# A change to a kernel

A Trainium2 kernel in raw Bass. Each change is traced through the code before it is run; then its result is given, and at the end why.

## The inputs

The reference program's inputs, by name, type and shape:

~~~text
x: float32 [6250, 64]
src: int32 [200000]
dst: int32 [200000]
edge_attr_32: float32 [200000, 32]
edge_type_4: int32 [200000]
L0_gnn_W: float32 [4, 64, 64]
L0_gnn_b: float32 [4, 64]
L0_gnn_w_ih: float32 [192, 64]
L0_gnn_w_hh: float32 [192, 64]
L0_gnn_b_ih: float32 [192]
L0_gnn_b_hh: float32 [192]
L1_gnn_W: float32 [64, 64]
L1_gnn_a: float32 [1, 128]
L3_gnn_u: float32 [16, 1]
L3_gnn_W1: float32 [97, 128]
L3_gnn_b1: float32 [128]
L3_gnn_W2: float32 [128, 64]
L3_gnn_b2: float32 [64]
~~~

## The kernel

This version passes the check below. Parts that the changes do not touch are left out, as marked.

~~~python
import concourse.bass as bass
from concourse import mybir
from contextlib import ExitStack
from itertools import count
F32 = mybir.dt.float32
BF16 = mybir.dt.bfloat16
F16 = mybir.dt.float16
F32R = mybir.dt.float32r
I32 = mybir.dt.int32
U16 = mybir.dt.uint16
U8 = mybir.dt.uint8
ALU = mybir.AluOpType
ACT = mybir.ActivationFunctionType
AX = mybir.AxisListType
P = 128
N = 6250
NB = 49
NP = NB * P
# ... lines 19 to 29 left out
SW = 2048
# ... lines 31 to 37 left out
MARK = 1 << 29
# ... lines 39 to 45 left out
SEG = 256
NSG = SW // SEG
LIVE = -(-E // SW)
NX = -(-LIVE * NSG // P)
# ... lines 50 to 61 left out
LOT = 7
NL = NB // LOT
HALF = 25 * P
SPEC = 24
QW = 1568
# ... lines 67 to 150 left out
TURNS, COMPARED, LAST = handed_over()
def build(nc, x, src, dst, attr, etype, W0, b0, wih, whh, bih, bhh, W1g, a1, u3, W13, b13, W23, b23, out):
# ... lines 153 to 171 left out
    def sb(st, name, shape, dt=F32):
        return st.enter_context(nc.sbuf_tensor(f"{name}_{next(made)}", shape, dt))
    ps_all = top.enter_context(nc.psum_tensor("ps_all", [P, 8 * 512], F32))
    def bank(b, n=1):
        return ps_all[:, b * 512:(b + n) * 512]
    def along(ap, n):
        p, k = ap.shape
        return ap.rearrange("p (k a) -> p k a", a=1).broadcast_to((p, k, n))
    def across(ap, k):
        p, n = ap.shape
        return ap.rearrange("p (a n) -> p a n", a=1).broadcast_to((p, k, n))
# ... lines 183 to 200 left out
    with top:
# ... lines 202 to 212 left out
        key2_d = nc.dram_tensor("key2_d", (P * SW,), I32).ap()
        exF_d = nc.dram_tensor("exF_d", (3, NSG, P), F32).ap()
        exT_d = nc.dram_tensor("exT_d", (XR,), I32).ap()
# ... lines 216 to 221 left out
        ident = sb(top, "ident", [P, P])
        tri = sb(top, "tri", [P, P])
        ones = sb(top, "ones", [P, P])
# ... lines 225 to 227 left out
        endI = sb(top, "endI", [P, NB], I32)
        rowI = sb(top, "rowI", [P, NB], I32)
        cross = sb(top, "cross", [P, NB])
        ex = {n: sb(top, "ex_" + n, [P, NSG]) for n in ("src", "dst", "type", "cnt")}
        X = sb(top, "X", [P, NB, D])
        core = ExitStack()
        G = sb(core, "G", [P, NP])
        with Phase() as ph:
            t = "g_"
            s_ld = sems(ph, *(t + f"piece{k}" for k in range(4)))
            s_cx = sems(ph, t + "compared0", t + "compared1")
            s_pt = sems(ph, t + "keysturned0", t + "keysturned1")
            s_ye = sems(ph, t + "partners0", t + "partners1")
            (s_c, s_z, s_zt, s_in, s_keys, s_v, s_pl, s_ix0, s_ct0, s_ixp, s_ctp, s_ix, s_ct, s_wz, s_xl, s_wl, s_tp, s_wt,
             s_var, s_dev, s_f, s_tr, s_cp, s_zero, s_zx) = sems(ph, *(t + n for n in (
                 "const", "cleared", "zerotile", "edges", "keys", "dve", "nextkeys", "places", "counts", "placesturned",
                 "countsturned", "placed", "counted", "rawclear", "features", "weights", "weightsturned", "weightsset",
# ... lines 245 to 263 left out
            idxT = sb(ph, "idxT", [P, SW], I32)
            cT = sb(ph, "cT", [P, SW], U8)
            one8 = sb(ph, "one8", [P, 1], U8)
            eid = sb(ph, "eid", [P, EC], I32)
# ... lines 268 to 277 left out
            MK = [flat[:, 512 + k * (QW // 4):512 + (k + 1) * (QW // 4)].bitcast(U8) for k in range(2)]
            r32 = flat[:, 4 * GW + 5 * P + NX * D:4 * GW + 5 * P + NX * D + KT * D]
            idxF = idxT[:, :].bitcast(F32)
            tt = [idxF[:, k * GW:(k + 1) * GW] for k in range(2)]
            nn = [idxF[:, (2 + k) * GW:(3 + k) * GW] for k in range(2)]
            Wg = [sb(ph, f"Wg{h}", [P, 4 * D]) for h in range(2)]
            Wt = [sb(ph, f"Wt{h}", [P, KT * D]) for h in range(2)]
            biasB = sb(ph, "biasB", [P, KT * D])
            gb = sb(ph, "gb", [P, 4])
            brow = sb(ph, "brow", [1, 6 * D])
            small = [sb(ph, n, [P, NB]) for n in ("m1", "v1", "sd")]
            nx = sb(ph, "nx", [P, 1])
            six = sb(ph, "six", [P, 1])
            sgn = sb(ph, "sgn", [P, 2])
            e8 = {n: sb(ph, "e_" + n, [P, NSG]) for n in ("key", "dead", "full", "lo", "hi", "q", "r", "a", "b", "ok")}
            e1 = {n: sb(ph, "e_" + n, [P, 1]) for n in ("a", "b", "raw", "first", "sum", "now")}
            i8 = {n: sb(ph, "i_" + n, [P, NSG], I32) for n in ("a", "b", "src", "at", "place", "msg")}
            i1 = {n: sb(ph, "j_" + n, [P, 1], I32) for n in ("a", "b", "to", "spare")}
            exT = sb(ph, "exT", [P, NX], I32)
            edge = sb(ph, "edge", [P, NB], I32)
            below = sb(ph, "below", [P, NB])
            need = sb(ph, "need", [1, NB], I32)
            exC = sb(ph, "exC", [P, NX])
# ... lines 301 to 305 left out
            srcI, dstI, etI, t1, t2 = (slot(k, LC, I32) for k in range(5))
            same, runs = slot(5, SW + 1), slot(6, SW)
# ... lines 308 to 312 left out
            Xb = [R1[:, k * SW:(k + 1) * SW] for k in range(2)]
            yb = R1[:, 2 * SW:2 * SW + 1024]
# ... lines 315 to 320 left out
            accs = bank(0, 7).rearrange("p (b n) -> p b n", b=7)
            psT = bank(7)[:, 0:KT * D]
            psE = [bank(k)[:, 0:KT * D] for k in range(2)]
# ... lines 324 to 326 left out
            def turned(b, h):
                return bank(4 * b + 2 * h, 2)
# ... lines 329 to 334 left out
                    eng.wait_ge(s_us, n - 5)
            def rz_of(st, j):
                if j % 3 < 2:
                    return RZ[j % 3]
                free = ring[:, (PPS * (st + 1) - 2) % 6, :].bitcast(F32)
                return free[:, 0:2 * GW].rearrange("p (k n) -> p k n", k=2)
            def contracted(st, eng):
# ... lines 342 to 347 stand in the diff
                pool.memset(ones[:, :], 1.0).then_inc(s_z, 1)
                pool.iota(iota[:, :], [[1, P]], base=0, channel_multiplier=0,
                          allow_small_or_imprecise_dtypes=True).then_inc(s_c, 1)
                pool.iota(six[:, :], [[1, 1]], base=0, channel_multiplier=1,
                          allow_small_or_imprecise_dtypes=True).then_inc(s_c, 1)
                pool.wait_ge(s_z, 2)
                pool.affine_select(out=ident[:, :], in_=ident[:, :], compare_op=ALU.not_equal, fill=1.0, base=0,
                                   pattern=[[-1, P]], channel_multiplier=1).then_inc(s_c, 1)
                pool.affine_select(out=tri[:, :], in_=ones[:, :], compare_op=ALU.is_gt, fill=0.0, base=0,
                                   pattern=[[1, P]], channel_multiplier=-1).then_inc(s_c, 1)
                pool.iota(idxT[:, :], [[1, SW]], base=0, channel_multiplier=SW).then_inc(s_c, 1)
# ... lines 359 to 362 left out
                def extra_placed():
                    pool.wait_ge(s_exo, 1)
                    pool.wait_ge(s_zx, 16 * 4)
                    for j in range(NSG):
                        pool.indirect_dma_start(ext_d, bass.IndirectOffsetOnAxis(i8["place"][:, j:j + 1], 0),
                                                one8[:, :], None).then_inc(s_xs, 16)
                def gathered(st):
                    if st == 0:
                        pool.wait_ge(s_ext, 32)
                    n = NB * (st + 1)
                    for k in range(3):
                        pool.wait_ge(s_td[k], 16 * ((n + 2 - k) // 3))
# ... lines 375 to 385 stand in the diff
                    col = a * P + g
                    pool.indirect_dma_start(mat_d, bass.IndirectOffsetOnAxis(idxT[:, col:col + 1], 0),
                                            cT[:, col:col + 1], None).then_inc(s_sc[g % 8], 16)
                    if k == EXTRA_GROUP * GC:
                        extra_placed()
                        gathered(0)
                last = NGC - 1
                pool.wait_ge(s_sc[last % 8], sum(16 * (min(NCOL, (x + 1) * GC) - x * GC) for x in range(last % 8, NGC, 8)))
                pool.sem_inc(s_done, 1)
# ... lines 395 to 399 left out
                for n in range(NS):
# ... lines 401 to 411 left out
                    if 0 <= j < NSG:
# ... lines 413 to 430 left out
                pool.wait_ge(s_cw, 32 * NSG)
            @block.sync
            def _(sp):
                cut = 112
                for tile, a in ((srcI, src), (dstI, dst), (etI, etype)):
                    for lo, hi in ((0, cut), (cut, LP)):
                        sp.dma_start(tile[lo:hi, :], a[lo * LC:hi * LC].rearrange("(p c) -> p c", c=LC)).then_inc(s_in, 16)
# ... lines 438 to 443 left out
                for k in range(4):
                    lo, hi = k * 2 * NP, min((k + 1) * 2 * NP, NX * NP)
                    sp.dma_start(wide[:, lo:hi], z8[:, 0:hi - lo]).then_inc(s_zx, 16)
# ... lines 447 to 451 left out
                for st in range(STEPS):
                    for c in walk(st):
# ... lines 454 to 458 left out
                        for k in range(pieces(c)):
# ... lines 460 to 462 left out
                            if st == 0 and c == NB and k == 0:
                                sp.wait_ge(s_xs, 16 * NSG)
# ... lines 465 to 478 left out
            def _(pe):
                def sorting(n):
                    for t in range(ROUNDS):
                        for h in range(2):
                            at, cur = TURNS[t][h]
                            pe.wait_ge(s_cx[n], at)
                            to = turned(t % 2, h)
                            for a in range(8):
                                col = (8 * h + a) * P
                                mm = pe.transpose(to[:, a * P:(a + 1) * P], Xb[cur][:, col:col + P], ident[:, :])
# ... lines 489 to 501 stand in the diff
                    pe.transpose(psw[:, k, :], raw8[:, k, :], ident[:, :])
                pe.matmul(bank(6)[0:1, 64:64 + NB], ones[:, 0:1], below[:, :], start=True, stop=True)
                one = ones[0:1, 0:1]
                for rows in (slice(0, D), slice(D, 2 * D)):
                    for c, parts in enumerate(((0, 3), (1, 4), (2,), (5,))):
                        for n, r in enumerate(parts):
                            mm = pe.matmul(bank(6)[rows, c:c + 1], brow[:, r * D:(r + 1) * D], one, start=n == 0,
# ... lines 509 to 511 left out
                pst = [bank(2 + 2 * k, 2).rearrange("p (k m) -> p k m", k=8) for k in range(2)]
                for i in range(NL):
                    if i >= 2:
                        pe.wait_ge(s_cp, i - 1)
                    for k in range(LOT):
                        mm = pe.transpose(pst[i % 2][:, k, :], S[:, i * LOT + k, :], ident[:, :])
# ... lines 518 to 521 left out
                def product(c, to):
                    at = slice(c * P, (c + 1) * P)
# ... lines 524 to 528 left out
                def pair(n, lhsT, j, first):
                    for h in range(2):
                        mm = pe.matmul(accs[h * D:(h + 1) * D, j, 0:GW], lhsT,
                                       ring[:, n % 6, h * HQ + j * GW:h * HQ + (j + 1) * GW], start=first, stop=True,
# ... lines 533 to 559 left out
                def gates(st):
                    for j in range(NG):
# ... lines 562 to 569 left out
                        for k in range(4):
                            for h in range(2):
                                rows = slice(D, P) if h == 0 else slice(0, D)
                                mm = pe.matmul(bank(4 * (j % 2) + k)[rows, 0:GW], Wg[h][:, k * D:(k + 1) * D],
# ... lines 574 to 599 left out
            def _(act):
                def sorting(n):
                    for t in range(ROUNDS):
                        k = 12 + t // 2
                        for h in range(2):
                            act.wait_ge(s_pt[n], 2 * t + h + 1)
                            v, y = turned(t % 2, h), yb[:, h * 512:(h + 1) * 512]
                            if t % 2 == 0 and k < LEVELS:
# ... lines 608 to 610 left out
                                act.activation(y[:, :, 0, :], v[:, :, 0, 1, :], ACT.Copy, scale=-1.0)
                                act.activation(y[:, :, 1, :], v[:, :, 1, 1, :], ACT.Copy).then_inc(s_ye[n], 1)
                            else:
                                v = v.rearrange("p (o t d) -> p o t d", t=2, d=D)
                                y = y.rearrange("p (o d) -> p o d", d=D)
                                act.activation(y, v[:, :, 1, :], ACT.Copy,
# ... lines 617 to 624 left out
                        (raw8[:, 4, D:2 * D], W0v[0:P, :]), (raw8[:, 5, D:2 * D], W0v[P:2 * P, :]),
                        (raw8[:, 6, 0:D], W0v[0:P, :]), (raw8[:, 7, 0:D], W0v[P:2 * P, :]),
                        (brow[:, 0:3 * D], bih.rearrange("(a n) -> a n", a=1)),
                        (brow[:, 3 * D:6 * D], bhh.rearrange("(a n) -> a n", a=1))):
                    act.dma_start(dst_ap, src_ap).then_inc(s_wl, 16)
                act.dma_start(biasB[:, :], b0.rearrange("(a k) h -> a (k h)", a=1).broadcast_to((P, KT * D))).then_inc(s_xl, 16)
                act.wait_ge(s_keys, 1)
                for tile, rows in node_rows(Xin, x):
                    act.dma_start(tile, rows).then_inc(s_xl, 16)
# ... lines 634 to 641 stand in the diff
                    act.dma_start(exF_d[k, :, :].rearrange("j p -> p j"), ex[n][:, :],
                                  allow_slow_non_contiguous=True).then_inc(s_exl, 16)
                act.dma_start(exT_d[0:live].rearrange("(j p) -> p j", p=LIVE), i8["msg"][0:LIVE, :],
                              allow_slow_non_contiguous=True).then_inc(s_exl, 16)
                act.dma_start(exC_d[0:live].rearrange("(j p) -> p j", p=LIVE), ex["cnt"][0:LIVE, :],
                              allow_slow_non_contiguous=True).then_inc(s_exl, 16)
                act.dma_start(exT_d[live:XR].rearrange("(p a) -> p a", a=1), e1["now"][0:over, :].bitcast(I32),
                              allow_slow_non_contiguous=True).then_inc(s_exl, 16)
                act.dma_start(exC_d[live:XR].rearrange("(p a) -> p a", a=1), e1["now"][0:over, :],
                              allow_slow_non_contiguous=True).then_inc(s_exl, 16)
                act.dma_start(csum_d[NP * NP:NP * NP + P, :], e1["now"][:, :]).then_inc(s_exl, 16)
                act.wait_ge(s_exl, 16 * 8)
                act.dma_start(exT[:, :], exT_d.rearrange("(g r) -> r g", r=P), allow_slow_non_contiguous=True).then_inc(s_ext, 16)
                act.dma_start(exC[:, :], exC_d.rearrange("(g r) -> r g", r=P), allow_slow_non_contiguous=True).then_inc(s_ext, 16)
                norm_act(act, lnT, s_var, s_dev)
                for i in range(NL):
                    act.wait_ge(s_tr, i + 1)
                    ps = bank(2 + 2 * (i % 2), 2)[:, 0:LOT * P]
                    lo, hi = i * LOT * P, (i + 1) * LOT * P
                    mid = min(max(HQ, lo), hi)
                    for rows, a, b in ((slice(D, P), lo, mid), (slice(0, D), mid, hi)):
                        if b > a:
                            cp = act.activation(G[rows, a:b], ps[rows, a - lo:b - lo], ACT.Copy)
                    cp.then_inc(s_cp, 1)
                sorting(1)
                act.wait_ge(s_cx[1], COMPARED)
                act.dma_start(key2_d.rearrange("(p c) -> p c", p=P), Xb[LAST].bitcast(I32)).then_inc(s_k2o, 16)
# ... lines 669 to 671 left out
                act.dma_start(srcK[1:P, 0:1], srcK[0:P - 1, EC:EC + 1], allow_slow_non_contiguous=True).then_inc(s_k2s, 16)
# ... lines 673 to 678 left out
                def upto(last):
                    nonlocal converted
                    while converted <= last:
                        n = converted
                        if WIDENED[n][0] == "act":
# ... lines 684 to 686 left out
                            act.activation(to[:, 0, :], two[:, 0, :], ACT.Copy)
                            act.activation(to[:, 1, :], two[:, 1, :], ACT.Copy).then_inc(s_cva, 1)
                        converted += 1
                def sums_out(c, lo, hi):
                    for o in range(lo, hi):
                        n = c * NQ + o
                        own, to = all4[:, o * QW:(o + 1) * QW], MK[o % 2] if c < NB - 1 else MKlast
# ... lines 694 to 701 left out
                        act.activation(to, own, ACT.Sign).then_inc(s_mk, 1)
# ... lines 703 to 715 left out
                def stored(n):
# ... lines 717 to 725 left out
                    if part == 0 and j < NSG:
                        if j:
                            act.wait_ge(s_cv, j)
                        act.dma_start(exB, exF_d[:, j, :].rearrange("(a k) n -> a k n", a=1).broadcast_to((P, 3, P))).then_inc(s_exb, 16)
                def grown(st):
# ... lines 731 to 734 left out
                    for j in range(NG):
                        act.activation(G[0:D, j * GW:(j + 1) * GW], accs[0:D, j, 0:GW], ACT.Copy).then_inc(s_eva, 1)
                    def sigmoids(j):
# ... lines 738 to 740 left out
                        for k in range(2):
                            sg = act.activation(rz_of(st, j)[:, k, :], bank(4 * (j % 2) + k)[:, 0:GW], ACT.Sigmoid,
# ... lines 743 to 776 left out
            def _(dve):
                link = Chain(dve, s_v)
                def sorting(n):
                    done, at, cur = 0, [0, 0], [0, 0]
                    def half(buf, h):
                        return Xb[buf][:, h * 1024:(h + 1) * 1024]
                    def ended(ins, halves):
                        nonlocal done
                        done += 1
                        ins.then_inc(s_cx[n], 1)
                        for h in halves:
                            at[h], cur[h] = done, 1 - cur[h]
                    def ready(h):
                        if at[h]:
                            dve.wait_ge(s_cx[n], at[h])
# ... lines 792 to 810 left out
                    def whole_stage():
                        for h in range(2):
                            ready(h)
                        a, b = (Xb[k].rearrange("p (t d) -> p t d", t=2) for k in (cur[0], 1 - cur[0]))
# ... lines 815 to 862 left out
                    assert done == COMPARED and cur == [LAST, LAST]
                    dve.wait_ge(s_cx[n], COMPARED)
                def odd_negated():
                    odd = Xb[0].rearrange("p (c t) -> p c t", t=2)[:, :, 1]
                    link(dve.tensor_scalar(odd, odd, -1.0, None, ALU.mult))
                dve.memset(zt, 0.0).then_inc(s_zt, 1)
                link(dve.memset(Xb[0], PAD))
# ... lines 870 to 874 left out
                link(dve.memset(nx[:, :], -1.0))
                dve.wait_ge(s_c, 5)
                link(dve.tensor_scalar(idxT[:, :], idxT[:, :], TRASH | MARK, None, ALU.bitwise_or))
                link(dve.tensor_copy(i1["a"][:, :], six[:, :]))
                link(dve.tensor_scalar(i1["b"][:, :], i1["a"][:, :], 1, None, ALU.bitwise_and))
# ... lines 880 to 883 left out
                link(dve.tensor_scalar(edge[:, :], iota[:, 0:NB], float(CB), float(CB), ALU.mult, ALU.add))
                link(dve.tensor_scalar(edge[:, :], edge[:, :], 16, MARK, ALU.logical_shift_left, ALU.bitwise_or))
                v = slice(0, LP)
                dve.wait_ge(s_in, 96)
                link(dve.tensor_scalar(t1[v, :], srcI[v, :], 1, None, ALU.bitwise_and))
                link(dve.tensor_scalar(srcI[v, :], srcI[v, :], 1, None, ALU.arith_shift_right))
                link(dve.scalar_tensor_tensor(srcI[v, :], t1[v, :], float(HQ), srcI[v, :], ALU.mult, ALU.add))
                link(dve.scalar_tensor_tensor(t1[v, :], etI[v, :], float(NP), dstI[v, :], ALU.mult, ALU.add))
                link(dve.tensor_scalar(t2[v, :], t1[v, :], 9, None, ALU.arith_shift_right))
                dve.tensor_scalar(t1[v, :], t1[v, :], 511, MARK, ALU.bitwise_and, ALU.bitwise_or)
                link(dve.scalar_tensor_tensor(t2[v, :], srcI[v, :], float(CB), t2[v, :], ALU.mult, ALU.add))
                link(dve.tensor_scalar(t2[v, :], t2[v, :], 9, None, ALU.logical_shift_left))
                link(dve.tensor_tensor(Xb[0].bitcast(I32)[v, 0:LC], t1[v, :], t2[v, :], ALU.bitwise_or))
# ... lines 897 to 924 stand in the diff
                dve.tensor_scalar(i["a"], keyI, 9, None, ALU.logical_shift_right)
                link(dve.tensor_scalar(i["b"], keyI, 511, None, ALU.bitwise_and))
                link(dve.tensor_scalar(i["a"], i["a"], (1 << 19) - 1, None, ALU.bitwise_and))
                link(dve.tensor_scalar(e["ok"], ex["cnt"][:, :], 0.0, None, ALU.is_gt))
                dve.tensor_copy(e["hi"], i["a"])
                link(dve.tensor_copy(e["lo"], i["b"]))
                dve.tensor_tensor(e["hi"], e["hi"], e["ok"], ALU.mult)
                link(dve.tensor_tensor(e["lo"], e["lo"], e["ok"], ALU.mult))
                link(dve.tensor_scalar(i["a"], e["hi"], 1.0 / CB, None, ALU.mult))
                link(dve.tensor_copy(e["q"], i["a"]))
                link(dve.scalar_tensor_tensor(e["r"], e["q"], -float(CB), e["hi"], ALU.mult, ALU.add))
                dve.tensor_scalar(e["a"], e["r"], 0.0, None, ALU.is_lt)
                link(dve.tensor_scalar(e["b"], e["r"], float(CB), None, ALU.is_ge))
                link(dve.tensor_tensor(e["q"], e["q"], e["a"], ALU.subtract))
                link(dve.tensor_tensor(ex["src"][:, :], e["q"], e["b"], ALU.add))
                link(dve.scalar_tensor_tensor(e["r"], ex["src"][:, :], -float(CB), e["hi"], ALU.mult, ALU.add))
                link(dve.scalar_tensor_tensor(e["r"], e["r"], 512.0, e["lo"], ALU.mult, ALU.add))
                link(dve.tensor_scalar(ex["type"][:, :], e["r"], float(NP), None, ALU.is_ge))
                for k in range(2, KT):
                    link(dve.tensor_scalar(e["a"], e["r"], float(k * NP), None, ALU.is_ge))
                    link(dve.tensor_tensor(ex["type"][:, :], ex["type"][:, :], e["a"], ALU.add))
                link(dve.scalar_tensor_tensor(ex["dst"][:, :], ex["type"][:, :], -float(NP), e["r"], ALU.mult, ALU.add))
                dve.tensor_copy(i["src"], ex["src"][:, :])
                link(dve.tensor_copy(i["b"], ex["dst"][:, :]))
                link(dve.tensor_scalar(i["a"], i["b"], 1, None, ALU.bitwise_and))
                link(dve.tensor_scalar(i["b"], i["b"], 1, None, ALU.arith_shift_right))
                link(dve.scalar_tensor_tensor(i["b"], i["a"], float(HQ), i["b"], ALU.mult, ALU.add))
                link(dve.tensor_scalar(i["a"], i["b"], 7, None, ALU.arith_shift_right))
                dve.tensor_scalar(i["b"], i["b"], P - 1, None, ALU.bitwise_and)
                link(dve.scalar_tensor_tensor(i["at"], i["src"], float(NB), i["a"], ALU.mult, ALU.add))
                link(dve.tensor_scalar(i["at"], i["at"], 7, None, ALU.logical_shift_left))
                link(dve.tensor_tensor(i["at"], i["at"], i["b"], ALU.bitwise_or))
                dve.scalar_tensor_tensor(i["msg"], ex["src"][:, :], float(KT), ex["type"][:, :], ALU.mult, ALU.add)
                dve.tensor_scalar(e["a"], iota[:, 0:NSG], float(LIVE), six[:, 0:1], ALU.mult, ALU.add)
                link(dve.tensor_scalar(e["b"], iota[:, 0:NSG], float(P), six[:, 0:1], ALU.mult, ALU.add))
                link(dve.scalar_tensor_tensor(e["a"], e["a"], float(NP), ex["dst"][:, :], ALU.mult, ALU.add))
                link(dve.tensor_scalar(e["b"], e["b"], float(APART), float(XR * NP), ALU.mult, ALU.add))
                link(dve.tensor_tensor(e["a"], e["a"], e["b"], ALU.subtract))
                link(dve.tensor_tensor(e["a"], e["a"], e["ok"], ALU.mult))
# ... lines 964 to 970 stand in the diff
                dve.sem_inc(s_f, 1)
                dve.wait_ge(s_tp, 1)
                psw = bank(0, 2).rearrange("p (k m) -> p k m", k=8)
                for h in range(2):
                    dve.tensor_copy(Wg[h][:, :].rearrange("p (k m) -> p k m", k=2), psw[:, 2 * h:2 * h + 2, :])
                    dve.tensor_scalar(Wt[h][:, :].rearrange("p (k m) -> p k m", k=2), psw[:, 4 + 2 * h:6 + 2 * h, :], UNIT, None, ALU.mult)
                dve.tensor_scalar(need[:, :], bank(6)[0:1, 64:64 + NB], 1.0, None, ALU.max)
                link(dve.tensor_copy(gb[:, :], bank(6)[:, 0:4]))
                dve.sem_inc(s_wt, 1)
                link(dve.tensor_scalar(biasB[:, :], biasB[:, :], UNIT, None, ALU.mult))
                link(dve.memset(Xb[0], PAD))
                link(dve.tensor_scalar(t1[v, :], srcI[v, :], float(OFF), None, ALU.add))
                link(dve.tensor_scalar(t1[v, :], t1[v, :], SIZE_BITS, None, ALU.logical_shift_left))
                dve.wait_ge(s_c, 6)
                link(dve.tensor_tensor(Xb[0].bitcast(I32)[v, 0:LC], t1[v, :], etI[v, :], ALU.bitwise_or))
                odd_negated()
                sorting(1)
                spare = slot(0, EC, I32)
# ... lines 989 to 991 left out
                link(dve.tensor_scalar(eid[:, :], eid[:, :], (1 << SIZE_BITS) - 1, None, ALU.bitwise_and))
                link(dve.tensor_scalar(eid[:, :], eid[:, :], float(E - 1), None, ALU.min))
                dve.sem_inc(s_eid, 1)
                dve.sem_inc(s_k2, 1)
# ... lines 996 to 998 left out
                link(dve.tensor_tensor(whole[:, :], srcK[:, EC:EC + 1], srcK[:, 0:1], ALU.is_equal))
                converted = 0
                def upto(last):
                    nonlocal converted
                    while converted <= last:
                        n = converted
                        if WIDENED[n][0] == "dve":
                            widen_ready(dve, n)
                            two, to = raw[:, n % 4, :].bitcast(U16), ring[:, n % 6, :].bitcast(U16)
                            for lo, hi in ((0, QW), (QW, HQ)):
                                dve.tensor_scalar(to[:, lo:hi], two[:, lo:hi], 255, None, ALU.bitwise_and)
                                sh = dve.tensor_scalar(to[:, HQ + lo:HQ + hi], two[:, lo:hi], 8, None, ALU.logical_shift_right)
                            sh.then_inc(s_cvd, 1)
                        converted += 1
                def message(st, c):
                    b = NB * st + c
                    to, own = T3[b % 3], t32[:, b % 3, :]
                    r3, t3 = (z.rearrange("p (k m) -> p k m", k=KT) for z in (r32, own))
# ... lines 1017 to 1021 left out
                    dve.tensor_tensor(own, psT, biasB[:, :], ALU.add).then_inc(s_tc, 1)
# ... lines 1023 to 1036 left out
                def added(c):
# ... lines 1038 to 1041 left out
                    parts = [slice(o * QW // 2, (o + 1) * QW // 2) for o in range(2 * NQ)]
# ... lines 1043 to 1055 left out
                    dve.sem_inc(s_base, 1)
                    if c == NB - 1:
                        return
                    for o in range(NQ):
# ... lines 1060 to 1062 left out
                        for h in range(4):
                            at = slice(o * QW + h * sumW, o * QW + (h + 1) * sumW)
# ... lines 1065 to 1088 left out
                def scanned(n, q):
                    own = slab[n % 2]
                    if q == 0:
                        dve.wait_ge(s_at[n % 2], 16 * SLAB * (n // 2 + 1))
                        link(dve.tensor_tensor(keep[:, :], srcK[:, n * SLAB + 1:(n + 1) * SLAB + 1], srcK[:, n * SLAB:(n + 1) * SLAB],
                                               ALU.is_equal))
                        link(dve.tensor_scalar(keepM[:, :], keep[:, :], 2.0, 1.0, ALU.mult, ALU.subtract))
                        link(dve.tensor_scalar(keepM[:, :], keepM[:, :], BIG, None, ALU.mult))
                    for f in range(q * FA // 2, (q + 1) * FA // 2):
                        dve.tensor_tensor_scan(own[:, :, FA + f], keepM[:, :], own[:, :, f], state[:, FA + f:FA + f + 1],
                                               ALU.min, ALU.max)
                        sc = dve.tensor_tensor_scan(own[:, :, f], keep[:, :], own[:, :, f], state[:, f:f + 1], ALU.mult, ALU.add)
                    if q == 1:
                        link(sc)
                        link(dve.tensor_copy(state[:, :], own[:, SLAB - 1, :]))
                        dve.sem_inc(s_su, 1)
                        j, part = divmod(n, 2)
                        if part == 1 and j < NSG:
                            fixed(j)
                def fixed(j):
                    one = {n: a[:, :] for n, a in e1.items()}
                    own = {n: a[:, j:j + 1] for n, a in ex.items()}
                    dve.wait_ge(s_exb, 16 * (j + 1))
                    dve.wait_ge(s_cg, 16 * (j + 1))
                    dve.tensor_copy(i1["to"][:, :], i1["spare"][:, :])
                    link(dve.tensor_scalar(eq, exB[:, 0, :], own["src"], None, ALU.is_equal))
                    link(dve.scalar_tensor_tensor(eq2, exB[:, 1, :], own["dst"], eq, ALU.is_equal, ALU.mult))
# ... lines 1116 to 1118 left out
                    link(dve.scalar_tensor_tensor(eq2, iota[:, :], six[:, 0:1], eq, ALU.is_lt, ALU.mult,
                                                  accum_out=one["first"]))
                    dve.tensor_scalar(one["a"], one["first"], 0.0, None, ALU.is_equal)
                    link(dve.tensor_scalar(one["b"], own["cnt"], 0.0, None, ALU.is_gt))
# ... lines 1123 to 1125 left out
                    dve.sem_inc(s_cv, 1)
                def grown(st):
# ... lines 1128 to 1138 left out
                    def after(j):
# ... lines 1140 to 1148 left out
                        dve.sem_inc(s_h, 1)
# ... lines 1150 to 1179 left out
        with Phase() as ph:
# ... lines 1181 to 1199 left out
            def _(pe):
# ... lines 1201 to 1206 left out
                pe.matmul(psn[:, 128:128 + NB], ones[:, :], cn_src[:, :], start=True, stop=True).then_inc(s_pre, 1)
# ... lines 1208 to 1214 left out
            def _(dve):
# ... lines 1216 to 1218 left out
                dve.sem_inc(s_c, 1)
# ... lines 1220 to 1229 left out
                dve.sem_inc(s_hot, 1)
                dve.wait_ge(s_pe, 1)
                link(dve.tensor_tensor(cn_src[:, :], psn[:, 0:NB], cn_src[:, :], ALU.add))
                dve.sem_inc(s_hot, 1)
                dve.wait_ge(s_ld, 16 * 5)
                for g in range(13):
                    lo, hi = g * 4, min(g * 4 + 4, NB)
# ... lines 1237 to 1262 left out
        with ExitStack() as late:
            H = sb(late, "H", [P, NB, D])
            a_s = sb(late, "a_s", [P, 2, NB])
            with Phase() as ph:
# ... lines 1267 to 1270 left out
                S = sb(ph, "S", [P, NB, 2 * D])
# ... lines 1272 to 1307 left out
                def _(pe):
                    pe.wait_ge(s_tail, 1)
                    pe.transpose(pc[0:2 * FA, 0:P], state[:, :], ident[:, :])
                    pe.transpose(pc[0:2 * FA, P:2 * P], contE[:, :], ident[:, :]).then_inc(s_turn, 1)
                    pe.wait_ge(s_ld, 32)
                    pe.transpose(psw[:, 0:P], raw[:, :], ident[:, :])
                    pe.matmul(psw[:, 128:128 + 2 * D], ones[0:1, :], ar[:, :], start=True, stop=True).then_inc(s_tp, 1)
                    pe.wait_ge(s_w, 1)
                    pe.wait_ge(s_in, 1)
                    for i in range(NL):
# ... lines 1318 to 1328 left out
                        if i == 1:
                            pe.wait_ge(s_rows, 1)
                            pe.transpose(pc[:, 2 * P:2 * P + 2 * FA], carryR[:, 0:P],
                                         ident[0:2 * FA, 0:2 * FA]).then_inc(s_back, 1)
                    pe.wait_ge(s_dt, 1)
                    pe.transpose(psw[0:NB, 0:P], a_s[:, 1, :], ident[:, :]).then_inc(s_row, 1)
                @block.scalar
                def _(act):
                    norm_act(act, tiles, s_var, s_dev)
                    for i in range(NL):
# ... lines 1339 to 1341 left out
                        act.activation(stT[:, i % 2, :, :], pst[i % 2][:, 0:LOT, :], ACT.Copy).then_inc(s_c, 1)
                @block.vector
                def _(dve):
                    link = Chain(dve, s_v)
                    dve.tensor_copy(contE[:, :], whole[:, 0:1].broadcast_to((P, 2 * FA))).then_inc(s_tail, 1)
                    norm_dve(dve, link, X[:, :, :], S[:, :, D:2 * D], tiles, s_var, s_dev)
                    dve.sem_inc(s_in, 1)
# ... lines 1349 to 1361 left out
                    dve.sem_inc(s_rows, 1)
# ... lines 1363 to 1373 left out
                    dve.sem_inc(s_dt, 1)
# ... lines 1375 to 1381 left out
                    dve.sem_inc(s_cut, 1)
# ... lines 1383 to 1414 left out
            with Phase() as ph:
# ... lines 1416 to 1418 left out
                (s_rd, s_one, s_clr, s_v, s_b, s_r, s_u, s_e, s_pr, s_hd, s_mm, s_m, s_x, s_o, s_tn, s_on, s_lk, s_last) = sems(
# ... lines 1420 to 1452 left out
                def _(sp):
                    sp.dma_start(ad[:, :], dot_d.rearrange("(a n) -> a n", a=1).broadcast_to((P, NP))).then_inc(s_rd, 16)
# ... lines 1455 to 1465 left out
                    for s in range(NB):
                        if s + 2 < NB:
                            sp.wait_ge(s_b, s + 1)
# ... lines 1469 to 1472 left out
                def _(dve):
# ... lines 1474 to 1483 left out
                    def largest(s):
# ... lines 1485 to 1492 left out
                        dve.scalar_tensor_tensor(bias[s % 2][:, :], a_s[:, 0, s:s + 1], 0.2, lk[:, :], ALU.mult,
                                                 ALU.add).then_inc(s_b, 1)
# ... lines 1495 to 1521 left out
                def _(act):
                    def positive(n):
                        s, k = divmod(n, NU)
                        if k == 0:
                            act.wait_ge(s_b, s + 1)
# ... lines 1527 to 1552 left out
                def _(pe):
# ... lines 1554 to 1556 left out
                    pe.matmul(bank(7), ones3[0:3, :], ad3[0:3, 0:512], start=True, stop=True).then_inc(s_clr, 1)
# ... lines 1558 to 1581 left out
            with Phase() as ph:
# ... lines 1583 to 1652 left out
                def _(sp):
                    for u, (h, kind, s) in enumerate(units):
# ... lines 1655 to 1659 left out
                        else:
                            hi = min((h + 1) * HALF, NP)
                            sp.dma_start(C[u % NC][:, 0:hi - h * HALF], base_d[s * P:(s + 1) * P, h * HALF:hi]).then_inc(s_ld[u % NC], 16)
# ... lines 1663 to 1672 left out
                def _(dve):
# ... lines 1674 to 1687 left out
                    def nodes_in(g, lo, v):
# ... lines 1689 to 1692 left out
                        dve.sem_inc(s_on, 1)
                    norm_dve(dve, link, X[:, :, :], F[:, :, :], tiles, s_var, s_dev)
                    dve.sem_inc(s_fd, 1)
# ... lines 1696 to 1699 left out
                    for i in range(len(units)):
# ... lines 1701 to 1704 left out
                        elif i == 9:
                            dve.wait_ge(s_bt, 1)
                            dve.tensor_copy(b1c[:, :], psm[:, 0:1])
                            dve.tensor_copy(b2b[:, :], psm[:, 8:8 + D]).then_inc(s_b, 1)
                            dve.wait_ge(s_b, 1)
# ... lines 1710 to 1739 left out
                        elif i == NU + 7:
                            link(dve.tensor_tensor(sg[:, :, 2 * FA:K3], sg[:, :, 0:FA], along(rc[:, :], FA), ALU.mult))
                            dve.sem_inc(s_f3, 1)
# ... lines 1743 to 1747 left out
                        if part == 2 and 0 <= n < NM:
# ... lines 1749 to 1751 left out
                            if n == 6:
                                dve.wait_ge(s_x, n + 1)
                                dve.sem_inc(s_sum, 1)
# ... lines 1755 to 1758 left out
                    dve.sem_inc(s_sum, 1)
                @block.scalar
                def _(act):
                    act.dma_start(exI[:, :], exT_d.rearrange("(g r) -> r g", r=P), allow_slow_non_contiguous=True).then_inc(s_exl, 16)
                    act.dma_start(exN[:, :], exC_d.rearrange("(g r) -> r g", r=P), allow_slow_non_contiguous=True).then_inc(s_exl, 16)
                    norm_act(act, tiles, s_var, s_dev)
                    def widen(u):
# ... lines 1766 to 1772 left out
                        if kind == "block":
                            n = sum(k for _, k in BANKS[h])
                            act.activation(to[:, 0:n].bitcast(F32R), C[u % NC][:, 0:n].bitcast(U16), ACT.Copy).then_inc(s_wa, 1)
                            return
                        two = C[u % NC][:, :].bitcast(U8)[:, 0:NP].rearrange("p (n t) -> p t n", t=2)
                        if h == 0:
                            act.activation(to[:, 0:HQ].bitcast(F32R), two[:, 0, :], ACT.Copy)
                            act.activation(to[:, HQ:HALF].bitcast(F32R), two[:, 1, 0:HALF - HQ], ACT.Copy).then_inc(s_wa, 1)
                        else:
                            act.activation(to[:, 0:NP - HALF].bitcast(F32R), two[:, 1, HALF - HQ:HQ], ACT.Copy).then_inc(s_wa, 1)
# ... lines 1783 to 1786 left out
                    for i in range(len(units)):
                        widen(i + AHEAD)
                        if i == NU - 1:
                            act.wait_ge(s_us, NU)
                            for j in (0, 2, 4, 6):
                                at, n = BANKS[0][j]
                                act.activation(O[:, at:at + n], accs[:, j, 0:n], ACT.Copy).then_inc(s_c, 1)
                        n, part = divmod(i - FROM, 3)
                        if 0 <= n < NM and part == 0:
                            act.wait_ge(s_t, n + 1)
                            act.activation(stT[:, 0:many(n), :], wide[0:K3, 0:many(n), :], ACT.Copy).then_inc(s_c, 1)
# ... lines 1798 to 1801 left out
                    for j in range(6):
                        at, n = BANKS[1][j]
                        act.activation(O[:, at:at + n], accs[:, j, 0:n], ACT.Copy).then_inc(s_c, 1)
                @block.tensor
                def _(pe):
# ... lines 1807 to 1835 left out
                    for u, (h, kind, s) in enumerate(units):
                        if u == SOON:
                            pe.wait_ge(s_f, 2)
                        if u == 8:
# ... lines 1840 to 1842 left out
                            pe.matmul(psm[:, 8:8 + D], ones[0:1, :], b2r[:, :], start=True, stop=True).then_inc(s_bt, 1)
# ... lines 1844 to 1858 left out
                        if 0 <= g < 7:
                            if g == 0:
                                pe.wait_ge(s_c, 4)
                                pe.wait_ge(s_b, 1)
# ... lines 1863 to 1886 left out
~~~

## The check

Each version is built for the chip and then run in the instruction-level simulator with its race detector on. The run must end, and the outputs must be finite and agree with the reference within bounds. A version can fail by a data race, a semaphore race, a deadlock, NaN or inf, wrong values, a read of memory that it has not written, or a refusal by the build. The simulator fills memory that was never written with NaN and refuses most reads of bytes that still belong to an earlier tile.

## Change 1, to the kernel above

~~~diff
--- before.py
+++ after.py
@@ -342,6 +342,10 @@
                 eng.wait_ge(s_us, PPS * (st + 1))
             def block_of(st, c):
                 return BPS * (st - 1) + c
+            def placed_in(j):
+                return bank(j % 4)[:, j // 4 * SEG:(j // 4 + 1) * SEG]
+            def counted_in(j):
+                return bank(4 + j % 4)[:, j // 4 * SEG:(j // 4 + 1) * SEG]
             @block.gpsimd
             def _(pool):
                 pool.memset(ident[:, :], 0.0).then_inc(s_z, 1)
@@ -375,11 +379,12 @@
                     for g in range(NX):
                         pool.indirect_dma_start(te[:, g, :], None, msg_d,
                                                 bass.IndirectOffsetOnAxis(exT[:, g:g + 1], 0)).then_inc(s_te, 16)
-                pool.wait_ge(s_ix, 1)
-                pool.wait_ge(s_ct, 1)
                 pool.wait_ge(s_zero, 16 * NB * 2)
                 for k in range(NCOL):
                     g, a = divmod(k, GC)
+                    if g == 0 and a % 2 == 0:
+                        pool.wait_ge(s_ix, a // 2 + 1)
+                        pool.wait_ge(s_ct, a // 2 + 1)
                     if a == GC // 2 and g:
                         pool.wait_ge(s_sc[(g - 1) % 8], 16 * GC * ((g - 1) // 8 + 1))
                         pool.sem_inc(s_done, 1)
@@ -489,13 +494,17 @@
                             mm.then_inc(s_pt[n], 1)
                 pe.wait_ge(s_c, 5)
                 sorting(0)
-                for b, tile, s_a, s_b in ((0, Xb[LAST], s_ix0, s_ixp), (1, runs, s_ct0, s_ctp)):
-                    pe.wait_ge(s_a, 1)
-                    for a in range(16):
-                        mm = pe.transpose(bank(4 * b, 4)[:, a * P:(a + 1) * P], tile[:, a * P:(a + 1) * P], ident[:, :])
-                    mm.then_inc(s_b, 1)
-                pe.wait_ge(s_ix, 1)
-                pe.wait_ge(s_ct, 1)
+                for j in range(NSG):
+                    pe.wait_ge(s_ix0, j + 1)
+                    if j >= 4:
+                        pe.wait_ge(s_ix, j - 3)
+                        pe.wait_ge(s_ct, j - 3)
+                    for to, tile, s_b in ((placed_in(j), Xb[LAST], s_ixp), (counted_in(j), runs, s_ctp)):
+                        for a in range(2):
+                            mm = pe.transpose(to[:, a * P:(a + 1) * P], tile[:, j * SEG + a * P:j * SEG + (a + 1) * P], ident[:, :])
+                        mm.then_inc(s_b, 1)
+                pe.wait_ge(s_ix, NSG)
+                pe.wait_ge(s_ct, NSG)
                 pe.wait_ge(s_wl, 16 * 14)
                 psw = bank(0, 2).rearrange("p (k m) -> p k m", k=8)
                 for k in range(8):
@@ -634,8 +643,9 @@
                 sorting(0)
                 act.wait_ge(s_cx[0], COMPARED)
                 act.dma_start(nx[0:P - 1, :], Xb[LAST][1:P, 0:1], allow_slow_non_contiguous=True).then_inc(s_pl, 16)
-                act.wait_ge(s_ctp, 1)
-                act.activation(cT[:, :], bank(4, 4), ACT.Copy).then_inc(s_ct, 1)
+                for j in range(NSG):
+                    act.wait_ge(s_ctp, j + 1)
+                    act.activation(cT[:, j * SEG:(j + 1) * SEG], counted_in(j), ACT.Copy).then_inc(s_ct, 1)
                 act.wait_ge(s_exo, 1)
                 live, over = LIVE * NSG, XR - LIVE * NSG
                 for k, n in enumerate(("src", "dst", "cnt")):
@@ -897,28 +907,36 @@
                 dve.sem_inc(s_keys, 1)
                 odd_negated()
                 sorting(0)
-                K, other = Xb[LAST], Xb[1 - LAST]
+                K = Xb[LAST]
                 def ends(tile, at=SEG - 1):
                     return tile[:, 0:SW].rearrange("p (j s) -> p j s", s=SEG)[:, :, at]
                 e = {n: a[:, :] for n, a in e8.items()}
                 dve.tensor_scalar(below[:, :], edge[:, :].bitcast(F32), K[:, 0:1], None, ALU.is_gt)
                 link(dve.tensor_tensor(same[:, 1:SW], K[:, 1:SW], K[:, 0:SW - 1], ALU.is_equal))
-                dve.wait_ge(s_pl, 16)
-                link(dve.tensor_tensor(same[:, SW:SW + 1], K[:, SW - 1:SW], nx[:, :], ALU.is_equal))
-                dve.tensor_copy(e["key"], ends(K))
-                link(dve.tensor_copy(other, same[:, 1:SW + 1]))
-                link(dve.memset(ends(same, 0), 0.0))
-                link(dve.tensor_tensor_scan(runs, same[:, 0:SW], ones[:, 0:1].broadcast_to((P, SW)), 0.0, ALU.mult, ALU.add))
-                dve.sem_inc(s_ct0, 1)
-                link(dve.tensor_scalar(e["full"], ends(runs), float(SEG), None, ALU.is_ge))
-                link(dve.tensor_tensor(e["dead"], ends(other), e["full"], ALU.max))
-                link(dve.tensor_copy(ends(other), e["dead"]))
-                link(dve.copy_predicated(K, other.bitcast(I32), idxT[:, :].bitcast(F32)))
-                dve.sem_inc(s_ix0, 1)
+                link(dve.tensor_copy(e["key"], ends(K)))
+                def placed(j):
+                    dve.wait_ge(s_ixp, j + 1)
+                    dve.tensor_scalar(idxT[:, j * SEG:(j + 1) * SEG], placed_in(j).bitcast(I32), MARK - 1, None,
+                                      ALU.bitwise_and).then_inc(s_ix, 1)
+                for j in range(NSG):
+                    lo, hi = j * SEG, (j + 1) * SEG
+                    own = slice(j, j + 1)
+                    if j == NSG - 1:
+                        dve.wait_ge(s_pl, 16)
+                        dve.tensor_tensor(same[:, SW:SW + 1], e["key"][:, own], nx[:, :], ALU.is_equal)
+                    link(dve.memset(same[:, lo:lo + 1], 0.0))
+                    link(dve.tensor_tensor_scan(runs[:, lo:hi], same[:, lo:hi], ones[:, 0:1].broadcast_to((P, SEG)), 0.0,
+                                                ALU.mult, ALU.add))
+                    link(dve.tensor_scalar(e["full"][:, own], runs[:, hi - 1:hi], float(SEG), None, ALU.is_ge))
+                    link(dve.tensor_tensor(e["dead"][:, own], same[:, hi:hi + 1], e["full"][:, own], ALU.max))
+                    link(dve.tensor_copy(same[:, hi:hi + 1], e["dead"][:, own]))
+                    link(dve.copy_predicated(K[:, lo:hi], same[:, lo + 1:hi + 1].bitcast(I32), idxT[:, lo:hi].bitcast(F32)))
+                    dve.sem_inc(s_ix0, 1)
+                    if j:
+                        placed(j - 1)
+                placed(NSG - 1)
                 dve.tensor_tensor(ex["cnt"][:, :], ends(runs), e["dead"], ALU.mult)
                 link(dve.tensor_scalar(e["ok"], e["key"], 1e30, None, ALU.is_lt))
-                dve.wait_ge(s_ixp, 1)
-                dve.tensor_scalar(idxT[:, :], bank(0, 4).bitcast(I32), MARK - 1, None, ALU.bitwise_and).then_inc(s_ix, 1)
                 i = {n: a[:, :] for n, a in i8.items()}
                 keyI = e["key"].bitcast(I32)
                 link(dve.tensor_tensor(ex["cnt"][:, :], ex["cnt"][:, :], e["ok"], ALU.mult))
@@ -964,7 +982,7 @@
                 link(dve.tensor_tensor(i["place"], e["a"], e["b"], ALU.add))
                 dve.sem_inc(s_exo, 1)
                 dve.wait_ge(s_xl, 16 * 6)
-                dve.wait_ge(s_ctp, 1)
+                dve.wait_ge(s_ctp, NSG)
                 feat = S[:, :, D:2 * D]
                 norm_dve(dve, link, Xin, feat, lnT, s_var, s_dev)
                 link(dve.tensor_copy(S[:, :, 0:D], feat))
~~~

### Trace

1. The hunks, in order.
- Hunk 1 adds `placed_in(j)` (bank j%4) and `counted_in(j)` (bank 4+j%4), columns `j//4*SEG` onward, 256 wide. SEG=256, SW=2048, NSG=8.
- Hunk 2 (Pool) replaces the waits `s_ix>=1`, `s_ct>=1` by `a//2+1` inside the scatter loop, for g=0 and even a.
- Hunk 3 (PE) does 8 trips of four transposes, with waits on `s_ix0`, `s_ix`, `s_ct`, and final waits at NSG. The wait on `s_ct0` goes.
- Hunk 4 (ACT) copies `counted_in(j)` into `cT` per segment, on `s_ctp`, raising `s_ct`.
- Hunk 5 (DVE) does scan and `copy_predicated` per segment, drops `other`, uses `same` as mask, and adds `placed(j)` writing `idxT`.
- Hunk 6 changes the `s_ctp` wait from 1 to NSG.

2. PSUM layout. j=0: bank 0 and bank 4, columns 0:256. j=3: banks 3 and 7, 0:256. j=4: banks 0 and 4, 256:512. j=7: banks 3 and 7, 256:512. Each transpose writes 128 fp32 columns inside one bank. DVE reads only banks 0-3 and ACT only banks 4-7, both engines that may read PSUM.

3. Can PE write a bank while a reader is in it? The Trainium skill, PSUM — Partial Sum Buffer, states that two engines in one bank and quadrant collide even on different columns. At j=4 PE waits `s_ix>=1` and `s_ct>=1`. Those increments sit on `placed(0)` and on ACT's copy 0, the only new readers of banks 0 and 4 so far. At j=7 the waits are 4, which cover the readers of segment 3. In the other direction, `placed(j)` waits `s_ixp>=j+1`, raised on the last transpose into `placed_in(j)`. PE then writes bank 4+j%4, and next (j+1)%4, neither being the bank read. The same page says matmuls complete in program order, so the increment on the second transpose covers the first. Both directions have a wait.

4. Do earlier users of these banks from `sorting(0)` overlap trip 0? DVE ends its `sorting` with `dve.wait_ge(s_cx[n], COMPARED)` before any `s_ix0` increment, and PE trip 0 waits `s_ix0>=1`. The first bank written is gated by a DVE point after the sort, as before. ACT's printed reads of `turned` raise `s_ye`; the DVE lines that wait on it are left out. Banks 4-7 were formerly gated by `s_ct0`, which came earlier than this point, so the gate is no weaker.

5. Is there a cycle of waits? DVE trip j raises `s_ix0` to j+1, then `placed(j-1)` waits `s_ixp>=j`. PE trip j-1 needs `s_ix0>=j` (given) and, from j-1>=4, `s_ix>=j-4`, raised by `placed(j-5)` in an earlier DVE trip. For j=7: PE trip 6 needs `s_ix>=3`, from `placed(2)`. ACT copy j needs only `s_ctp>=j+1`, and ACT issues the `nx` DMA before its loop, so DVE's `s_pl>=16` at j=7 is reachable. Totals: `s_ix0`, `s_ixp`, `s_ctp`, `s_ix`, `s_ct` each reach 8, matching the NSG waits. Each has one incrementing engine. `s_ct0` now has no printed use. The chain runs to its end.

6. Are `runs` and K complete when PE reads segment j? The scan into `runs[:, lo:hi]` and the `copy_predicated` into `K[:, lo:hi]` are both linked and precede `dve.sem_inc(s_ix0, 1)`. The body of `Chain` is left out; its use before `sem_inc` is that of a completion wait. DVE trip j+1 touches other columns of K and `runs` than PE trip j reads. The single `s_ix0` wait replaces the removed `s_ct0` wait.

7. Values on DVE. Trip 0: `same[0]=0`, scan over 0:256, `dead[0]=max(same[256], full[0])`, written to `same[256]`, mask `same[1:257]`. Trip 1: the memset clears `same[256]` after the linked `copy_predicated` has read it, then scan over 256:512. Trip 7: `same[2048]` comes from `e["key"][:,7]`, the saved K[2047], against `nx`; that write is unlinked, but the linked memset and scan follow before `same[:, 2048]` is read. `same[1:SW]` and `e["key"]` are computed before any K write. The mask equals the old `other` with its ends set to `dead`. `ex["cnt"]` reads `runs` and `e["dead"]`, both complete. The mask is an I32 view; it and the other operands are in SBUF, [128,256]. Results match.

8. `idxT` is now both read and written in the loop. `copy_predicated` trip j reads columns of segment j; `placed(j-1)` writes segment j-1, already read in the linked trip before. `placed(7)` follows trip 7's link. Each trash value is read before it is replaced.

9. Who else reads K while DVE writes it? ACT: `act.wait_ge(s_cx[0], COMPARED)` then `act.dma_start(nx[0:P - 1, :], Xb[LAST][1:P, 0:1], ...).then_inc(s_pl, 16)`. The source is column 0 of K on partitions 1-127. In the old code `dve.wait_ge(s_pl, 16)` stood before the only `copy_predicated(K, ...)`. Now it stands under `if j == NSG - 1`. Trip 0 executes `copy_predicated(K[:, 0:256], ...)`, whose destination includes column 0, with no wait on `s_pl`.

10. Does another chain order that write after the DMA's read? DVE's waits between `sorting(0)` and that write are only its own links on `s_v`. The first foreign wait is `s_ixp>=1` in `placed(0)`, which comes in trip 1, after the write. Even a path through `s_ct` would not help: the Trainium skill, DMA: Bandwidth & Descriptors, gives the full completion increment as the ordering a kernel has, and ACT's later copy says only that the DMA was issued. So the DMA read of `K[1:128, 0]` and the DVE write of it are unordered. If the write lands first where `same[:,1]` is set, `nx` receives a trash index and `same[2048]` on the partition before can be wrong. The missing order exists on every schedule, whatever the data. This is a data race on SBUF.

11. Pool scatter. `col = a * P + g`. For g=0, a=0 and 1 read columns 0 and 128 (segment 0, wait 1); a=2 reads 256 (wait 2); a=14 reads 1792 (segment 7, wait 8). The value of GC is left out; the largest wait is 8 for GC=16, which `a * P` within 2048 columns allows. Later g read the same segments after the same waits. The waits match the columns.

12. Later users. PE's `psw` transposes into banks 0-1 and the bank 6 matmuls follow `s_ix>=8` and `s_ct>=8`. DVE's `s_ctp>=8` before `norm_dve` means PE has read all of `runs` and, by matmul order, K. No tile is added, so space is unchanged.

13. Weighing. Banks, counts, values and Pool waits close. One fault remains: the trip-0 `copy_predicated` into `K[:, 0:256]` against the `nx` DMA reading column 0, left unordered by the moved `s_pl` wait. Wrong values are only a possible consequence and would show later. The forecast is that the race detector reports this pair first.

Verdict before the run: it fails with a data race (chance of passing: 5 in 100).

### Result

The version failed with a data race.

~~~text
RaceCondition: Single-core race (core 0)
WRITE(R1_17) without proper synchronization with prior op READ(R1_17) that updates g_nextkeys to 16, but this WRITE only waited on g_nextkeys >= 0. The prior op is SDMA packets on HWDGE queue of Activation (qActDynamicHW) engines 0 (#20 on engine 0).
Prior Instruction I-49250 : ACT DMACopy wait:S[g_compared0]>=335 out=[dt.float32@nx_38_set:[[1, 127], [1, 1]]] in=[dt.float32@R1_17_set+6272:[[6272, 127], [1, 1]]] queue=qActDynamicHW mode=Copy oob_is_err=True cce_op=AluOpType.bypass single_packet=False ant_dge_precooked=False  update:S[g_nextkeys]+=16
Current Instruction I-54165 : DVE CopyPredicated wait:S[g_dve]>=26 out=[dt.float32@R1_17_set:[[6272, 128], [1, 256]]] in=[dt.int32@ring_16_set+15681:[[25088, 128], [1, 256]], dt.float32@idxT_18_set:[[2048, 128], [1, 256]]]  update:S[g_dve]++1
~~~

## Trying a fix

Steps 9 and 10 found it: I-49250 is ACT's `nx` DMA, reading column 0 of `Xb[LAST]` in R1_17 and raising g_nextkeys (`s_pl`) to 16; I-54165 is trip 0's `copy_predicated` over 256 columns. `s_pl` >= 16 must precede this first write of K.

~~~diff
--- before.py
+++ after.py
@@ -923,5 +923,4 @@
                     own = slice(j, j + 1)
                     if j == NSG - 1:
-                        dve.wait_ge(s_pl, 16)
                         dve.tensor_tensor(same[:, SW:SW + 1], e["key"][:, own], nx[:, :], ALU.is_equal)
                     link(dve.memset(same[:, lo:lo + 1], 0.0))
@@ -931,4 +930,6 @@
                     link(dve.tensor_tensor(e["dead"][:, own], same[:, hi:hi + 1], e["full"][:, own], ALU.max))
                     link(dve.tensor_copy(same[:, hi:hi + 1], e["dead"][:, own]))
+                    if j == 0:
+                        dve.wait_ge(s_pl, 16)
                     link(dve.copy_predicated(K[:, lo:hi], same[:, lo + 1:hi + 1].bitcast(I32), idxT[:, lo:hi].bitcast(F32)))
                     dve.sem_inc(s_ix0, 1)
~~~

The full count of 16 now stands before the first write of K, and the same DVE stream reads `nx` only in trip 7, so both uses are ordered. ACT issues the DMA before it waits on `s_ctp`, so the earlier wait closes no cycle. No count or tile changes. The remaining risk is a second fault in the per-segment handovers or in left-out users of `same`, `runs` or `idxT`; their printed orders hold. Chance of passing: 87 in 100.

The patched version passed the check.

The run confirms that waiting for `s_pl` >= 16 before trip 0's `copy_predicated` removes the reported race, and no second fault showed in the check; the patched version was not run on a chip. The patch cures the fault. It gives up the overlap of the `nx` DMA with that copy and with trips 1 to 6, while the segment-wise handovers stay. A wait just before the loop would also order the pair, but would hold back trip 0's memset and scan too.

## Why change 1 failed

The message points to the deciding rule: the write must be ordered after the DMA's read, here by a wait for its update to the full count. The Trainium skill, DMA: Bandwidth & Descriptors, likewise names the full completion increment as the ordering a kernel has. Before the change, `dve.wait_ge(s_pl, 16)` stood ahead of the only `copy_predicated(K, ...)` and so protected the DMA's source as well as `nx`.

A chip is exposed too (not run): if the write lands first on a partition whose `same[:, 1]` is set, `nx` receives a trash index and `same[:, SW:SW + 1]` of the partition before is compared against the wrong key.

The trace in hindsight. Steps 9 and 10 decided it. One claim is false: step 4 called the gate on banks 4-7 no weaker than before. In the old code both `s_ct0` and `s_ix0` were raised after `dve.wait_ge(s_pl, 16)`, and PE waited on both before writing those banks, while change 1 raises `s_ix0` to 1 without that wait. The message does not concern this gate. The patched version again puts the `s_pl` wait before the first `s_ix0` increment, so its run does not show whether the weaker gate was enough.

Step 4 rested on left-out DVE waits on `s_ye`, step 6 on the left-out body of `Chain`, and step 11 on a guessed GC of 16. The patched version leaves the bank layout, the later per-segment waits and the Pool waits as they were, and it passed, so those are settled for the simulator's check, not for the chip. The trace named no second fault, and the run showed none.

To carry over. When an in-place write is split into segments and a wait on a DMA's completion semaphore moves to a later trip, check what that DMA reads as well as what it delivers. The first compute write that overwrites the DMA's source must be ordered after that DMA's completion, here by its full completion count, or the DMA must read a copy that no trip overwrites.
